# A change to a kernel

A Trainium2 kernel in raw Bass. Each change is traced through the code before it is run; then its result is given, and at the end why.

## The inputs

The reference program's inputs, by name, type and shape:

~~~text
x: float32 [16, 256, 256]
ctx_1024: float32 [16, 256, 256]
L0_attn_Wqkv: float32 [256, 768]
L0_attn_Wproj: float32 [256, 256]
L0_attn_lambda_q1: float32 [128]
L0_attn_lambda_k1: float32 [128]
L0_attn_lambda_q2: float32 [128]
L0_attn_lambda_k2: float32 [128]
L0_xattn_w_q: float32 [256, 256]
L0_xattn_w_k: float32 [256, 256]
L0_xattn_w_v: float32 [256, 256]
L0_xattn_w_o: float32 [256, 256]
L0_xattn_b_o: float32 [256]
L0_ffn_sg_w: float32 [512, 256]
L0_ffn_su_w: float32 [512, 256]
L0_ffn_sd_w: float32 [256, 512]
L0_ffn_router_w: float32 [8, 256]
L0_ffn_routing_bias: float32 [8]
L0_ffn_wg: float32 [8, 512, 256]
L0_ffn_wu: float32 [8, 512, 256]
L0_ffn_wd: float32 [8, 256, 512]
L1_attn_in_proj_w: float32 [1288, 256]
L1_attn_conv_w: float32 [768, 1, 4]
L1_attn_conv_b: float32 [768]
L1_attn_norm_w: float32 [512]
L1_attn_out_proj_w: float32 [256, 512]
L1_attn_dt_bias: float32 [8]
L1_attn_A_log: float32 [8]
L1_attn_D_param: float32 [8]
L1_xattn_Wq: float32 [256, 256]
L1_xattn_bq: float32 [256]
L1_xattn_Wk: float32 [256, 256]
L1_xattn_bk: float32 [256]
L1_xattn_Wv: float32 [256, 256]
L1_xattn_bv: float32 [256]
L1_xattn_Wo: float32 [256, 256]
L1_xattn_bo: float32 [256]
L1_ffn_wi_w: float32 [1024, 256]
L1_ffn_wo_w: float32 [256, 1024]
L1_ffn_lora_As: float32 [8, 16, 256]
L1_ffn_lora_Bs: float32 [8, 1024, 16]
L1_ffn_top_k_indices: int32 [2]
L1_ffn_top_k_values: float32 [2]
~~~

## The kernel

This version passes the check below. Parts that the changes do not touch are left out, as marked.

~~~python
import math
from contextlib import ExitStack
import numpy as np
import concourse.bass as bass
import concourse.mybir as mybir
from concourse.alu_op_type import AluOpType as ALU
ACT = mybir.ActivationFunctionType
AX = mybir.AxisListType
F32 = mybir.dt.float32
F32R = mybir.dt.float32r
BF16 = mybir.dt.bfloat16
I32 = mybir.dt.int32
U32 = mybir.dt.uint32
P = 128
B = 16
S = 256
D = 256
QT = S // P
KT = D // P
HD = 16
EPS = 1e-5
LAMBDA_INIT = 0.8 - 0.6 * math.exp(-0.3)
MASKED = -1e30
class Step:
    def __init__(self, j, c, count=B):
        self.j, self.c, self.count = j, c, count
    def at(self, d=0):
        return self.j * 2 + (self.c + d)
    def nth(self, d=0):
        return self.j + (self.c + d) // 2
    def parity(self, d=0):
        return (self.c + d) % 2
    def has(self, d):
        return not isinstance(self.j, int) or 0 <= self.at(d) < self.count
    def done(self, d=0):
        if isinstance(self.j, int):
            return min(max(self.at(d) + 1, 0), self.count)
        return self.at(d) + 1
def batches(eng, body, first, last, peel_head, peel_tail, count=B):
    lo, hi = first + peel_head, last + 1 - peel_tail
    pairs = (hi - lo) // 2
    for t in range(first, lo):
        body(Step(0, t, count))
    with eng.Fori(0, pairs) as j:
        body(Step(j, lo, count))
        body(Step(j, lo + 1, count))
    for t in range(lo + 2 * pairs, last + 1):
        body(Step(0, t, count))
def product3(pe, out, a, b, start, stop, **kw):
# ... lines 50 to 55 stand in the diff
        self.numbers = []
    def sb(self, name, shape, dt=F32):
        return self.stack.enter_context(self.nc.sbuf_tensor(f"{self.stage}_{name}", shape, dt))
    def ps(self, name, shape=(P, 512), dt=F32):
        return self.stack.enter_context(self.nc.psum_tensor(f"{self.stage}_{name}", list(shape), dt))
    def sem(self, name):
        semaphore = self.stack.enter_context(self.nc.semaphore(f"{self.stage}_{name}"))
        self.numbers.append(semaphore.num)
        return semaphore
    def sems(self, name, n=2):
        return [self.sem(f"{name}{i}") for i in range(n)]
    def block(self):
        self.stack.callback(self.clear_semaphores)
        return self.stack.enter_context(self.nc.Block())
    def clear_semaphores(self):
        with self.nc.Block() as block:
            @block.gpsimd
            def _(pool):
                first = last = None
                for number in sorted(self.numbers):
                    if first is None or number != last + 1:
                        if first is not None:
                            pool.sem_clear(range(first, last + 1))
                        first = number
                    last = number
                pool.sem_clear(range(first, last + 1))
class Lasting:
    def __init__(self, nc, stack, a):
# ... lines 84 to 90 stand in the diff
        self.stored = {stage: m.sems(f"stored_{stage}_") for stage in ("self", "cross", "moee", "ssm", "causal")}
        self.tables_there = m.sem("tables_there")
    def load_constants(self, sp, loaded):
        sp.dma_start(self.identb[:], self.a["identb"]).then_inc(loaded, 16)
        sp.dma_start(self.mask[:], self.a["mask"]).then_inc(loaded, 16)
        sp.dma_start(self.ones[:], self.a["ones"]).then_inc(loaded, 16)
    def wait_stored(self, eng, stage, count=B):
        for p in range(2):
            eng.wait_ge(self.stored[stage][p], (count + 1 - p) // 2 * 16)
class RowNorm:
    def __init__(self, m, x_in, x_out, y_done, y_out):
        self.m, self.y_done = m, y_done
        self.x_rows = x_in.rearrange("(b q p) d -> b p q d", q=QT, p=P)
        self.o_rows = x_out.rearrange("(b q p) d -> b p q d", q=QT, p=P)
        self.x_res = [m.sb(f"x_res{i}", [P, QT, D]) for i in range(2)]
        self.y_out = y_out
        self.r, self.stats, self.mv = m.sb("r", [P, QT, D]), m.sb("stats", [P, QT, 6]), m.sb("mv", [P, QT, 2])
        self.gate, self.var_eps, self.rstd = m.sb("gate", [P, 1]), m.sb("var_eps", [P, QT]), m.sb("rstd", [P, QT])
        self.neg_half = m.sb("neg_half", [P, QT])
        self.half_set = m.sem("half_set")
        self.res_loaded, self.stored = m.sems("res_loaded"), m.sems("stored")
        self.r_ready, self.stat_ready, self.mean_ready, self.eps_ready = (
            m.sem("r_ready"), m.sem("stat_ready"), m.sem("mean_ready"), m.sem("eps_ready"))
        self.rstd_ready, self.out_ready = m.sem("rstd_ready"), m.sem("out_ready")
    def load(self, sp, st, d):
        p = st.parity(d)
        if st.has(d - 2):
            sp.wait_ge(self.r_ready, st.done(d - 2))
        sp.dma_start(self.x_res[p][:], self.x_rows[st.at(d)]).then_inc(self.res_loaded[p], 16)
    def store(self, sp, st, d):
        sp.wait_ge(self.out_ready, st.done(d))
        sp.dma_start(self.o_rows[st.at(d)], self.y_out[st.parity(d)][:]).then_inc(self.stored[st.parity(d)], 16)
    def all_stored(self, sp):
        for p in range(2):
            sp.wait_ge(self.stored[p], B // 2 * 16)
    def residual(self, dve, st, d, banks, row_scale=None):
        n, p = st.done(d), st.parity(d)
        dve.wait_ge(self.y_done, n)
        dve.wait_ge(self.res_loaded[p], (st.nth(d) + 1) * 16)
        if st.has(d - 1):
            dve.wait_ge(self.out_ready, st.done(d - 1))
        for q in range(QT):
            if row_scale is None:
                last = dve.tensor_tensor(self.r[:, q, :], banks[q], self.x_res[p][:, q, :], ALU.add)
            else:
                last = dve.scalar_tensor_tensor(self.r[:, q, :], banks[q], row_scale[:, q:q + 1],
                                                self.x_res[p][:, q, :], ALU.mult, ALU.add)
        last.then_inc(self.r_ready, 1)
    def moments(self, dve, st, d):
        n = st.done(d)
        dve.wait_ge(self.r_ready, n)
        for q in range(QT):
# ... lines 143 to 171 left out
def cross_attention(nc, stage, x_in, x_out, ctx_t, biases, has_qkv_bias, causal, place_ahead, there, lasting, before,
                    ahead, kept=None):
    H, PAIRS = 16, 8
    TERMS = 3 * HD
    HALF = P // 2
# ... lines 177 to 179 left out
    with ExitStack() as stack:
        m = Memory(nc, stack, stage)
        w_hi = m.sb("w_hi", [P, 4, KT, D], F32R)
        w_lo = m.sb("w_lo", [P, 4, KT, D], F32R)
        ident, identb, mask, ones = lasting.ident, lasting.identb, lasting.mask, lasting.ones
# ... lines 185 to 218 left out
        max_ps = [m.ps(f"max_ps{i}", (P, 2, 512)) for i in range(2)]
# ... lines 220 to 222 left out
        qk_dram = [nc.dram_tensor(f"{stage}_qk{i}", (2, TERMS, H * S), F32, kind="Internal").ap()
# ... lines 224 to 259 left out
        def _(sp):
# ... lines 261 to 267 left out
            def load_stack(st, tile):
# ... lines 269 to 271 left out
                for ab in range(2):
                    h0 = 8 * tile + 4 * ab
                    sp.dma_start(stacks[p][ab * HALF:ab * HALF + TERMS, :, 4 * tile:4 * tile + 4, :].bitcast(F32),
                                 qk_dram[p][:, :, h0 * S:(h0 + 4) * S].rearrange("w r (h s) -> r w h s", s=S)
                                 ).then_inc(stacked[tile][p], 16)
            def save(st, which, hi, both, split, hi_ready, lo_ready, saved):
                rows = qk_dram[st.parity(3)][which].rearrange("(t e) (h c) -> (e h) t c", e=HD, c=2 * S)
                parts = split[:].rearrange("p l k s -> p l (k s)").bitcast(F32)
                sp.wait_ge(hi_ready, st.done(3))
                sp.dma_start(rows[:, hi, :], parts[:, 0, :]).then_inc(saved, 16)
                sp.wait_ge(lo_ready, st.done(3))
                sp.dma_start(rows[:, both:both + 2, :], parts).then_inc(saved, 16)
# ... lines 284 to 310 left out
        def _(pe):
# ... lines 312 to 321 left out
            def project(w, hi, lo, done):
                for f in range(KT):
                    for k in range(KT):
                        cols = slice(f * P, (f + 1) * P)
# ... lines 326 to 329 left out
            def rows_product(w, hi, lo, done):
                for q in range(QT):
                    for k in range(KT):
                        cols = slice(q * P, (q + 1) * P)
# ... lines 334 to 338 left out
                pe.wait_ge(xlo_ready, st.done(3))
                if not st.has(2):
                    pe.wait_ge(w_hi_ready, 1)
                    pe.wait_ge(w_lo_ready, 1)
                project(0, x_hi, x_lo, q_done)
            def project_k(st):
                if st.has(-2):
                    pe.wait_ge(r_ready, st.done(-2))
                elif st.has(1):
                    pe.wait_ge(v_kept, st.done(1))
                elif st.has(2):
                    pe.wait_ge(q_kept, st.done(2))
                pe.wait_ge(chi_ready, st.done(3))
                pe.wait_ge(clo_ready, st.done(3))
                if not st.has(2):
                    pe.wait_ge(k_hi_ready, 1)
                    pe.wait_ge(k_lo_ready, 1)
                project(1, c_hi[st.parity(3)], c_lo[st.parity(3)], k_done)
            def project_v(st):
                if st.has(2):
                    pe.wait_ge(q_kept, st.done(2))
                else:
                    pe.wait_ge(r_ready, st.done(-3))
                rows_product(2, c_hi[st.parity(1)], c_lo[st.parity(1)], v_done)
            def output(st):
                if st.has(1):
                    pe.wait_ge(v_kept, st.done(1))
                elif st.has(-3):
                    pe.wait_ge(r_ready, st.done(-3))
                pe.wait_ge(ohi_ready, 2 * st.done(-2))
                pe.wait_ge(olo_ready, 2 * st.done(-2))
                rows_product(3, o_hi, o_lo, y_done)
            def transpose_max(st, d, tile):
                p = st.parity(d)
                pe.wait_ge(max_kept, st.at(d) * PAIRS + 4 * tile + 4)
                pe.transpose(max_ps[1][0:H, 0, 0:P], neg_max[p][:, tile].rearrange("p a c q -> p (a c q)"),
                             ident[:]).then_inc(maxT_done, 1)
            def max_scores(st, i):
                p, (tile, par, a, col) = st.parity(1), place(i)
                if i % 4 == 0:
                    pe.wait_ge(stacked[tile][p], (st.nth(1) + 1) * 2 * 16)
                n = st.at(1) * PAIRS + i
                if i >= 2 or st.has(0):
                    pe.wait_ge(max_kept, n - 1)
                if i == 1 and st.has(0):
                    pe.wait_ge(maxT_kept, 2 * st.done(0))
                if i == 5:
                    pe.wait_ge(maxT_kept, 2 * st.at(1) + 1)
                for q in range(QT):
                    keys = P if causal and q == 0 else S
                    for ab in range(2):
                        at = slice(ab * HALF, ab * HALF + TERMS)
                        last = pe.matmul(max_ps[i % 2][:, ab, q * S:q * S + keys],
# ... lines 392 to 401 stand in the diff
                if i % 4 == 0:
                    pe.wait_ge(row_loaded[tile][p], (st.nth(0) + 1) * 32)
                n = st.at(0) * PAIRS + i
                if i >= 1 or st.has(-1):
                    pe.wait_ge(prob_ready, n)
                for j, k in enumerate((1, 0)):
                    first_q = P if causal and k == 1 else 0
                    for ab in range(2):
                        at = slice(ab * HALF, ab * HALF + TERMS + 1)
                        last = pe.matmul(score_ps[:, ab, j * S + first_q:(j + 1) * S],
                                         k_stack[p][at, col, k * P:(k + 1) * P], q_stack[p][at, col, first_q:],
                                         start=True, stop=True, skip_group_check=causal)
                last.then_inc(score_done, 1)
            def weighted(st, d, g):
                p, tile, par = st.parity(d), g // 2, g % 2
                pe.wait_ge(prob_masked if causal else prob_ready, st.at(d) * PAIRS + 2 * g + 2)
                if g == 0:
                    pe.wait_ge(v_padded, 2 * st.done(d))
                if par == 0 and (tile or st.has(d - 1)):
                    pe.wait_ge(comb_ready, st.at(d) * 2 + tile)
                for part in range(4):
                    k = part % 2
                    first_q = P if causal and k == 1 else 0
                    cols = slice((1 - k) * S + first_q, (2 - k) * S)
                    for quad in range(4):
                        rows = slice(32 * quad, 32 * quad + 32)
                        if part < 2:
                            lhs = v_pad[p][:, k, tile * 4 + quad, par, :, :].rearrange("p a e -> p (a e)")
                            out0 = 0
                        else:
                            lhs, out0 = ones[:, par, :], S
                        last = pe.matmul(out_ps[rows, out0 + first_q:out0 + S], lhs,
                                         probs[g][:, quad % 2, quad // 2, cols],
                                         start=(par == 0 and part == 0),
                                         stop=(par == 1 and part == 3), skip_group_check=True)
                last.then_inc(pv_done, 1)
            def body(st):
                for i in range(PAIRS):
                    if st.has(0):
                        scores(st, i)
                    if st.has(1):
                        max_scores(st, i)
                    if i == 0 and st.has(0):
                        transpose_max(st, 0, 1)
                    if i == 4 and st.has(1):
                        transpose_max(st, 1, 0)
                    if i == 5 and st.has(3):
                        transpose_x(st)
                    if i == 1 and st.has(-1):
                        weighted(st, -1, 3)
                    if i in (3, 5, 7) and st.has(0):
                        weighted(st, 0, i // 2 - 1)
                    if i == 0 and st.has(1):
# ... lines 455 to 464 left out
        def _(act):
# ... lines 466 to 486 left out
            def keep_max(st, d, tile):
# ... lines 488 to 490 left out
                nc.scalar.activation(max_row[:, tile, :], max_ps[1][0:H, 0, 0:P], ACT.Identity
                                     ).then_inc(maxT_kept, 1)
            def load_row(st, d, tile):
                p = st.parity(d)
                act.wait_ge(maxT_kept, st.at(d) * 2 + tile + 1)
                for ab in range(2):
                    at = ab * HALF + TERMS
                    row = q_stack[p][at:at + 1, tile * 4:(tile + 1) * 4, :].bitcast(F32)
                    act.dma_start(row.rearrange("o c (q t) -> o (c q) t", q=QT),
                                  max_row[ab * 8:(ab + 1) * 8, tile, :].bitcast(F32)
# ... lines 501 to 565 left out
        def _(dve):
# ... lines 567 to 579 left out
            def take_max(st, i):
# ... lines 581 to 584 left out
                bank = max_ps[i % 2]
                if causal:
                    dve.tensor_reduce(neg_max[p][:, tile, :, col % 4, 0:1], bank[:, :, 0:P], AX.X, ALU.max, negate=True)
                    last = dve.tensor_reduce(neg_max[p][:, tile, :, col % 4, 1:2], bank[:, :, S:2 * S], AX.X, ALU.max,
                                             negate=True)
                else:
                    last = dve.tensor_reduce(neg_max[p][:, tile, :, col % 4, :],
                                             bank[:].rearrange("p a (q k) -> p a q k", q=QT),
# ... lines 593 to 643 left out
        def _(pool):
# ... lines 645 to 665 left out
            def mask_probs(st, i):
                pool.wait_ge(prob_ready, st.at(0) * PAIRS + i + 1)
                diagonal = probs[i // 2][:, i % 2, :, P:3 * P].rearrange("p a (j t) -> p a j t", t=P)
                pool.sem_inc(inputs_there, 1)
                pool.affine_select(diagonal, diagonal, [[0, 2], [0, 2], [1, P]], ALU.is_ge, zero, base=0,
# ... lines 671 to 722 left out
def self_attention(nc, stage, x_in, x_out, weights, w_out, lambdas, coef_parts, lambda_init, lasting, aside, ahead):
    H, PAIRS, TILES, JQ, JK, GROUPS = 32, 16, 4, 32, 8, 8
    TERMS = 3 * HD
    HALF = P // 2
# ... lines 727 to 730 left out
    with ExitStack() as stack:
        m = Memory(nc, stack, stage)
# ... lines 733 to 743 left out
        ident, identb, mask, ones = lasting.ident, lasting.identb, lasting.mask, lasting.ones
# ... lines 745 to 781 left out
        max_ps = [m.ps(f"max_ps{i}", (P, 2, 512)) for i in range(2)]
# ... lines 783 to 818 left out
        def rows_of(ab, n):
            return slice(ab * HALF, ab * HALF + n)
# ... lines 821 to 825 left out
        def _(sp):
# ... lines 827 to 844 left out
            def load_queries(st, ab):
                p = st.parity(2)
                if st.has(1):
                    sp.wait_ge(max_done, st.at(1) * PAIRS + 2 + 2 * ab)
                sp.dma_start(q_raw[p][rows_of(ab, TERMS)].rearrange("r j t -> r (j t)").bitcast(F32),
                             q_dram[p][ab]).then_inc(landed[p], 16)
            sp.wait_ge(zeroed, FILLS)
            def body(st):
# ... lines 853 to 859 left out
                if st.has(2):
                    sp.wait_ge(saved, st.done(2) * SAVES)
                    for ab in range(2):
                        sp.dma_start(k_raw[p2][rows_of(ab, TERMS)].rearrange("r j t -> r (j t)").bitcast(F32),
                                     k_dram[p2][ab]).then_inc(landed[p2], 16)
# ... lines 865 to 885 left out
        def _(pe):
# ... lines 887 to 902 left out
            def features(f0, n, done):
                for f in range(n):
                    for k in range(KT):
                        cols = slice((f0 + f) * P, (f0 + f + 1) * P)
# ... lines 907 to 909 left out
            def rows_product(width, a_hi, a_lo, tiles, rhs, done):
                for q in range(QT):
                    for k in range(tiles):
                        cols = slice(q * P, (q + 1) * P)
# ... lines 914 to 916 left out
            def project_q(st, part):
                if part == 0:
                    if st.has(-1):
                        pe.wait_ge(r_ready, st.done(-1))
                    pe.wait_ge(xhi_ready, st.done(3))
                    pe.wait_ge(xlo_ready, st.done(3))
                else:
                    pe.wait_ge(q_kept, 2 * st.done(3) - 1)
                features(2 * part, 2, q_done)
            def project_k(st):
                pe.wait_ge(q_kept, 2 * st.done(3))
                features(4, 1, k_done)
            def project_v(st):
                pe.wait_ge(k_kept, st.done(3))
                rows_product(P, x_hi, x_lo, KT,
                             lambda k: (w_hi[:, k, 2 * D + P:], w_lo[:, k, 2 * D + P:]), v_done)
            def output_1(st):
                if not st.has(-1):
                    pe.wait_ge(w_lo_ready, 2)
                if st.has(3):
                    pe.wait_ge(v_kept, st.done(3))
                elif st.has(-1):
                    pe.wait_ge(r_ready, st.done(-1))
                pe.wait_ge(ohi_ready, TILES * st.done(0))
                pe.wait_ge(olo_ready, TILES * st.done(0))
                rows_product(D, o_hi, o_lo, TILES, lambda k: (wo_hi[:, k, :], wo_lo[:, k, :]), y1_done)
            def output_2(st):
                if st.has(3):
                    pe.wait_ge(xlo_ready, st.done(3))
                pe.wait_ge(yhi_ready, st.done(-1))
                pe.wait_ge(ylo_ready, st.done(-1))
                rows_product(D, y_hi, y_lo, QT,
                             lambda k: (wo_hi[:, TILES + k, :], wo_lo[:, TILES + k, :]), y_done)
            def transpose_max(st, d, tile):
                pe.wait_ge(max_kept, st.at(d) * PAIRS + 4 * tile + 4)
                pe.transpose(max_ps[1][0:2 * GROUPS, 0, 0:P], neg_max[:, tile].rearrange("p a c q -> p (a c q)"),
                             ident[:]).then_inc(maxT_done, 1)
            def max_scores(st, i):
                p, (tile, par, a, c) = st.parity(1), place(i)
                if i == 0:
                    pe.wait_ge(k_sorted, st.done(1))
                if i % 4 == 0:
                    pe.wait_ge(q_sorted[tile], st.done(1))
                n = st.at(1) * PAIRS + i
                if i >= 2 or st.has(0):
                    pe.wait_ge(max_kept, n - 1)
                if i % 4 == 1 and (i > 1 or st.has(0)):
                    pe.wait_ge(maxT_kept, st.at(1) * TILES + tile)
                for q in range(QT):
                    for ab in range(2):
                        rows = rows_of(ab, TERMS)
                        last = pe.matmul(max_ps[i % 2][:, ab, q * S:q * S + (q + 1) * P],
# ... lines 969 to 978 stand in the diff
                if i % 4 == 0:
                    pe.wait_ge(row_loaded[tile][p], (st.nth(d) + 1) * 16)
                if i >= 1 or st.has(d - 1):
                    pe.wait_ge(prob_ready, st.at(d) * PAIRS + i)
                for j, k in enumerate((1, 0)):
                    for ab in range(2):
                        rows = rows_of(ab, TERMS + 1)
                        last = pe.matmul(score_ps[:, ab, j * S + k * P:(j + 1) * S],
                                         k_stack[p][rows, tile, k * P:(k + 1) * P], q_stack[rows, 4 * tile + c, k * P:],
                                         start=True, stop=True, skip_group_check=True)
                last.then_inc(score_done, 1)
            def weighted(st, d, g):
                p, tile, par = st.parity(d), g // 2, g % 2
                pe.wait_ge(prob_masked, st.at(d) * PAIRS + 2 * g + 2)
                if g == 0:
                    pe.wait_ge(v_padded, 2 * st.done(d))
                if par == 0 and (tile or st.has(d - 1)):
                    pe.wait_ge(comb_ready, st.at(d) * TILES + tile)
                for part in range(4):
                    k = part % 2
                    first_q = P if k == 1 else 0
                    cols = slice((1 - k) * S + first_q, (2 - k) * S)
                    for quad in range(4):
                        rows = slice(32 * quad, 32 * quad + 32)
                        if part < 2:
                            lhs = v_pad[p][:, 2 * (4 * (quad // 2) + tile) + k, par, :, :].rearrange("p a e -> p (a e)")
                            out0 = 0
                        else:
                            lhs, out0 = ones[:, par, :], S
                        last = pe.matmul(out_ps[rows, out0 + first_q:out0 + S], lhs,
                                         probs[g % 4][:, quad % 2, quad // 2, cols],
                                         start=(par == 0 and part == 0),
                                         stop=(par == 1 and part == 3), skip_group_check=True)
                last.then_inc(pv_done, 1)
            def body(st):
                for i in range(PAIRS):
                    d, pair = now(st, i)
                    if st.has(d):
                        scores(st, d, pair)
                    if st.has(1):
                        max_scores(st, i)
                    if i == 0 and st.has(0):
                        transpose_max(st, 0, 3)
                    if i in (4, 8, 12) and st.has(1):
                        transpose_max(st, 1, i // 4 - 1)
                    if i in (1, 3, 5, 7, 9) and st.has(0):
                        weighted(st, 0, i // 2 + 3)
                    if i in (11, 13, 15) and st.has(1):
                        weighted(st, 1, i // 2 - 5)
                    if st.has(3):
                        if i == 0:
                            transpose_x(st)
# ... lines 1031 to 1042 left out
        def _(act):
            act.wait_ge(lam_step, 2)
            nc.scalar.activation(lam_exp[:], lam_sum[:], ACT.Exp).then_inc(lam_exp_ready, 1)
            def keep_max(st, d, tile):
# ... lines 1047 to 1049 left out
                nc.scalar.activation(max_row[:, tile, :], max_ps[1][0:2 * GROUPS, 0, 0:P], ACT.Identity
                                     ).then_inc(maxT_kept, 1)
            def load_row(st, d, tile):
                p = st.parity(d)
                act.wait_ge(maxT_kept, st.at(d) * TILES + tile + 1)
                rows = q_stack[TERMS:HALF + TERMS + 1:HALF, 4 * tile:4 * tile + 4, :].bitcast(F32)
                act.dma_start(rows.rearrange("a c (q t) -> a (c q) t", q=QT),
# ... lines 1057 to 1160 left out
        def _(dve):
# ... lines 1162 to 1192 left out
            def take_max(st, i):
# ... lines 1194 to 1197 left out
                bank = max_ps[i % 2]
                dve.tensor_reduce(neg_max[:, tile, :, c, 0:1], bank[:, :, 0:P], AX.X, ALU.max, negate=True)
                dve.tensor_reduce(neg_max[:, tile, :, c, 1:2], bank[:, :, S:2 * S], AX.X, ALU.max,
# ... lines 1201 to 1252 left out
        def _(pool):
# ... lines 1254 to 1262 left out
            def mask_probs(st, d, i):
                pool.wait_ge(prob_ready, st.at(d) * PAIRS + i + 1)
                diagonal = probs[i // 2 % 4][:, i % 2, :, P:3 * P].rearrange("p a (j t) -> p a j t", t=P)
                pool.sem_inc(inputs_there, 1)
                pool.affine_select(diagonal, diagonal, [[0, 2], [0, 2], [1, P]], ALU.is_ge, zero, base=0,
# ... lines 1268 to 1303 left out
            def split_q(st, part):
                pool.wait_ge(qhi_ready, 2 * st.done(3) - 1 + part)
                at = slice(2 * part, 2 * part + 2)
# ... lines 1307 to 1375 left out
def expert_tiles(nc, stage, x_kept, x_tiles, y_tiles, slot, weight, experts_in, experts_out,
# ... lines 1377 to 1382 left out
    with ExitStack() as stack:
        m = Memory(nc, stack, stage)
        x_tok = x_kept[:].rearrange("p b q d -> p (b q) d")
        ident, (table, rw, bias) = lasting.ident, routing
        before, ones = table[:, 0:P], table[:, P:2 * P]
# ... lines 1388 to 1396 left out
        rest, both, own, mine, place, total = e_low, e_mag, low, hit, key, (den, mag)
# ... lines 1398 to 1402 left out
        tiles, start = m.sb("tiles", [P, NE]), m.sb("start", [P, NE])
        past, count = m.sb("past", [P, ROUTED, NE]), m.sb("count", [P, ROUTED])
        tile_expert = m.sb("tile_expert", [P, ALL_TILES + 1])
        row = [m.sb(f"row{i}", [P, 2], U32) for i in range(2)]
# ... lines 1407 to 1491 left out
        def _(pe):
# ... lines 1493 to 1536 left out
            def expand(st, f):
# ... lines 1538 to 1544 left out
                for name, bank, cols in (("g", g_ps[f], gate_cols), ("u", u_ps[f], up_cols)):
                    for j in range(2):
                        for k in range(KT):
                            last = product3(pe, bank[:, j * TILE:(j + 1) * TILE],
# ... lines 1549 to 1552 left out
            def contract(st, f):
# ... lines 1554 to 1565 left out
                for q in range(TQ):
                    cols = slice(q * P, (q + 1) * P)
                    for j in range(2):
                        at = slice((2 * f + j) * D, (2 * f + j + 1) * D)
                        last = product3(pe, y_ps[p][:, q * D:(q + 1) * D],
                                        (h_hi[p][f][:, j, cols], h_lo[p][f][:, j, cols]),
                                        (out_hi[w][:, at], out_lo[w][:, at]),
                                        f == 0 and q == 0 and j == 0, f == PAIRS - 1 and j == 1, skip_group_check=True)
# ... lines 1574 to 1659 left out
        def _(dve):
# ... lines 1661 to 1665 left out
            by_token = lambda t: t[:].unsqueeze(2).broadcast_to([P, NT, NE])
            by_expert = lambda ap: ap.unsqueeze(1).broadcast_to([P, NT, NE])
# ... lines 1668 to 1708 left out
            def start_experts(src):
                chosen = src[:, NT - 1, :]
                then(dve.tensor_tensor(over[:], chosen.unsqueeze(2).broadcast_to([P, NE, DEPTH]),
                                       steps.unsqueeze(1).broadcast_to([P, NE, DEPTH]), ALU.is_gt))
# ... lines 1713 to 1732 left out
            def name_tiles(end):
                then(dve.tensor_tensor(past[:], end[:].unsqueeze(1).broadcast_to([P, ROUTED, NE]),
                                       tile_no.unsqueeze(2).broadcast_to([P, ROUTED, NE]), ALU.is_le))
# ... lines 1736 to 1884 left out
def state_space(nc, stage, y_tiles, slot, weight, routed_loaded, x_out, w_all, conv_w, conv_b, norm_w, w_out, dt_bias,
                a_log, d_cols, tri, lasting, w_loaded,
                ahead):
    N_IN, NH, HP, FT = 1288, 8, 64, 4
# ... lines 1889 to 1891 left out
    UNITS = ("B", "C", "x0", "x1", "x2", "dt", "x3", "z0", "z1", "z2", "z3")
    HALF = 6
# ... lines 1894 to 1897 left out
    with ExitStack() as stack:
        m = Memory(nc, stack, stage)
# ... lines 1900 to 1908 left out
        upto, gmask, one = triang[:, 0, :], triang[:, 0:3, :], triang[:, 1, 0:1]
        after, one_r = m.sb("after", [P, P], F32R), m.sb("one_r", [P, P], F32R)
# ... lines 1911 to 1956 left out
        steps_ready, turned = m.sem("steps_ready"), m.sem("turned")
# ... lines 1958 to 2003 left out
        def _(pe):
# ... lines 2005 to 2026 left out
            def project(n, i):
# ... lines 2028 to 2030 left out
                hi, lo, bank = x_hi[jp % 2], x_lo[jp % 2], in_ps[k % 2]
# ... lines 2032 to 2037 left out
                cols, out = ((slice(DT0, N_IN), bank[0:NH, :]) if name == "dt" else
                             (slice(COLUMN[name] * P, (COLUMN[name] + 1) * P), bank[:]))
# ... lines 2040 to 2043 left out
            def turn_steps(n):
# ... lines 2045 to 2047 left out
                bank = in_ps[(len(UNITS) * jp + UNITS.index("dt")) % 2]
                pe.wait_ge(steps_ready, jp + 1)
                for q in range(2 * QT):
                    last = pe.transpose(bank[:, q * NH:(q + 1) * NH], steps[:, q * P:(q + 1) * P], ident[0:NH, 0:NH])
                last.then_inc(turned, 1)
# ... lines 2053 to 2081 left out
            def to_rows(b):
                pe.wait_ge(silu_ready, 3 * (b // 2) + 3)
                for q in range(QT):
                    if b:
                        pe.wait_ge(decay_ready, 6 * b - 1 + q)
                    for f in range(FT):
                        cols = slice((b % 2 * QT + q) * P, (b % 2 * QT + q + 1) * P)
                        last = pe.transpose(e_ps[q][:, f * P:(f + 1) * P], xs[:, b // 2 % 2, f, cols], ident[:])
                    last.then_inc(rows_done, 1)
            def mix(n, blk):
# ... lines 2092 to 2097 left out
                for f in range(2):
                    for half in range(2):
                        h = 4 * blk + 2 * f + half
                        rows, cols = slice(half * HP, (half + 1) * HP), slice(h * HP, (h + 1) * HP)
                        out = y_ps[blk][rows, f * S:(f + 1) * S]
                        kw = dict(skip_group_check=True)
# ... lines 2104 to 2107 left out
            def output(b):
# ... lines 2109 to 2116 left out
                for q in range(QT):
                    cols = slice(q * P, (q + 1) * P)
                    for f in range(FT):
                        last = product3(pe, xT_ps[:, q * D:(q + 1) * D], (y_hi[:, f, cols], y_lo[:, f, cols]),
                                        (wo_hi[:, f, :], wo_lo[:, f, :]), f == 0, f == FT - 1)
                        if q == 0:
                            t, f0 = f // 2, f % 2 * 2
                            for g in (f0, f0 + 1):
                                one_sum = pe.matmul(g_ps[:, 448 + t:449 + t], square[:, g, t * P:(t + 1) * P], one,
                                                    start=g == 0, stop=g == FT - 1, skip_group_check=True)
# ... lines 2127 to 2184 left out
        def _(act):
# ... lines 2186 to 2196 left out
            def copy_steps(n):
# ... lines 2198 to 2201 left out
                if jp:
                    act.wait_ge(turned, jp)
# ... lines 2204 to 2355 left out
        def matrices(eng, n, u, ready):
            eng.wait_ge(decay_ready, 6 * n + u + 1)
            eng.wait_ge(gm_ready, n + 1)
            eng.tensor_tensor(mat[:, u, :, :], mat[:, u, :, :],
                              gm[:, u // 2, :].unsqueeze(1).broadcast_to([P, 4, P]), ALU.mult).then_inc(ready, 1)
        @block.vector
        def _(dve):
# ... lines 2363 to 2376 left out
            def spread(ap):
                return ap.unsqueeze(2).broadcast_to([P, NH, HP])
# ... lines 2379 to 2419 left out
            def time_steps(n):
# ... lines 2421 to 2423 left out
                bank = in_ps[(len(UNITS) * jp + UNITS.index("dt")) % 2]
                dve.wait_ge(turned, jp + 1)
                if jp:
                    dve.wait_ge(dt_ready, jp)
                dve.tensor_tensor(v[:], bank[:, 0:2 * QT * NH].rearrange("p (q h) -> p q h", h=NH),
                                  bias[:].unsqueeze(1).broadcast_to([P, 2 * QT, NH]), ALU.add).then_inc(v_ready, 1)
            def exponent_terms(n):
# ... lines 2431 to 2437 left out
                dve.tensor_tensor(a[:], dt[:], aneg[:].unsqueeze(1).broadcast_to([P, 2 * QT, NH]),
# ... lines 2439 to 2446 left out
            def high_terms(b):
                if b:
                    dve.wait_ge(e_done, 6 * b)
                for q in range(QT):
                    dve.tensor_tensor(rhs_hi[:, q, :, :], upto.unsqueeze(1).broadcast_to([P, NH, P]),
                                      a_hi[:, b % 2 * QT + q, :].bitcast(F32).unsqueeze(2).broadcast_to([P, NH, P]),
# ... lines 2453 to 2588 left out
        def _(pool):
# ... lines 2590 to 2625 left out
            def low_terms(b, q):
# ... lines 2627 to 2630 left out
                pool.tensor_tensor(rhs_lo[:, q, :, :], upto.unsqueeze(1).broadcast_to([P, NH, P]),
                                   a_lo[:, b % 2 * QT + q, :].bitcast(F32).unsqueeze(2).broadcast_to([P, NH, P]),
                                   ALU.mult).then_inc(rlo_ready, 1)
            def split_y(n, half):
                if half == 0:
# ... lines 2636 to 2638 left out
                f = slice(2 * half, 2 * half + 2)
# ... lines 2640 to 2690 left out
class FeedForwardInputs:
    F, FT, RANK = 1024, 8, 16
    def __init__(self, nc, stack, a):
        m = Memory(nc, stack, "given")
# ... lines 2695 to 2713 left out
def lora_feed_forward(nc, stage, x_in, x_out, given, lasting):
# ... lines 2715 to 2717 left out
    TERMS = 3 * SPAN
    BLOCKS = 2 * KT
    with ExitStack() as stack:
        m = Memory(nc, stack, stage)
# ... lines 2722 to 2761 left out
        def block_of(n):
            return n // 2, slice(n % 2 * 512, n % 2 * 512 + 512)
# ... lines 2764 to 2778 left out
        def _(pe):
# ... lines 2780 to 2786 left out
            rows, signed = (t[:].rearrange("p t k r -> p (t k r)") for t in pick)
            for d in range(KT):
                last = pe.matmul(u_ps[:, d * TERMS:(d + 1) * TERMS], a_in[:, d * P:(d + 1) * P], rows,
# ... lines 2790 to 2818 left out
            def expand(st, f):
# ... lines 2820 to 2827 left out
                for j in range(2):
                    cols = slice((2 * f + j) * P, (2 * f + j + 1) * P)
                    for k in range(KT):
                        last = product3(pe, z_ps[f][:, j * S:(j + 1) * S],
                                        (wm_hi[:, k, cols], wm_lo[:, k, cols]),
                                        (x_hi[p][:, k, :], x_lo[p][:, k, :]), j == 0 and k == 0, j == 1 and k == KT - 1,
                                        skip_group_check=True)
                last.then_inc(z_done, 1)
            def add_delta(st, f):
# ... lines 2837 to 2842 left out
                for j in range(2):
                    cols = slice((2 * f + j) * P, (2 * f + j + 1) * P)
                    last = pe.matmul(z_ps[f][:, j * S:(j + 1) * S], b_terms[:, cols], u_terms[p][:],
                                     start=False, stop=True, skip_group_check=True)
                last.then_inc(delta_done, 1)
            def contract(st, d, f):
# ... lines 2849 to 2856 left out
                for q in range(QT):
                    cols = slice(q * P, (q + 1) * P)
# ... lines 2859 to 2945 left out
        def _(dve):
# ... lines 2947 to 2972 left out
            def lower_b():
                dve.wait_ge(bhi_ready, 1)
                third = slice(2 * SPAN, TERMS)
                for f in range(2):
                    cols = slice(f * 512, (f + 1) * 512)
# ... lines 2978 to 2980 left out
            def lower_u(st, d):
                p, second = st.parity(d), slice(SPAN, 2 * SPAN)
# ... lines 2983 to 3031 left out
                        lower_wo(f)
                    if st.has(0):
                        n = st.at(0) * PAIRS + f
                        pool.wait_ge(ghi_ready, n + 1)
                        g_free(pool, st, f)
                        pool.tensor_tensor(g_lo[f][:].rearrange("p j s -> p (j s)"), g_full[f % 2][:],
                                           g_hi[f][:].bitcast(F32).rearrange("p j s -> p (j s)"),
                                           ALU.subtract).then_inc(glo_ready, 1)
                    if f < 2 and st.has(0) and not st.has(-1):
                        lower_wo(f + 2)
                    if f == 2 and st.has(-1):
                        norm.inverse_root(pool, st, -1)
            run(pool, body)
def decoder(nc, a, out):
    rows = B * S
    mid = [nc.dram_tensor(f"mid{i}", (rows, D), F32, kind="Internal").ap() for i in range(3)]
    x_tiles = nc.dram_tensor("x_tiles", (ALL_TILES * TILE, D), F32, kind="Internal").ap()
    with ExitStack() as stack:
        slots_filled = stack.enter_context(nc.semaphore("slots_filled"))
        swdge = [stack.enter_context(nc.semaphore(f"swdge_{n}"))
                 for n in ("first0", "first1", "second0", "second1", "scattered", "gathered0", "gathered1", "gathered2")]
        slots = x_tiles[SHARED * TILE:, :].rearrange("(b r) d -> b (r d)", b=B).rearrange("b (p c) -> b p c", p=P)
        lasting = Lasting(nc, stack, a)
        context = a["ctx_t"][0].rearrange("(k p) s -> p k s", p=P)
        ahead_of_use = Memory(nc, stack, "ahead")
        front = ahead_of_use.sb("front", [P, KT * STATE_IN])
        cross_there, shared_there, state_there, causal_there = (
            ahead_of_use.sem(name) for name in ("cross_there", "shared_there", "state_there", "causal_there"))
        def cross_ahead(sp):
            sp.dma_start(attention_weights(front[:]), a["cross0_w"]).then_inc(cross_there, 16)
            sp.dma_start(first_context(front[:]), context).then_inc(cross_there, 16)
        def fill_slots(sp, st):
            sp.dma_start(slots[st.at(0)], a["zeros"]).then_inc(slots_filled, 16)
        self_attention(nc, "self", a["x"], mid[0], a["self_w"], a["self_wo"], a["lambdas"], a["coef_parts"],
                       LAMBDA_INIT, lasting, fill_slots, cross_ahead)
        back = ahead_of_use.sb("back", [P, 2 * KT * FF + FF // P * D])
        cross_experts_and_state_space(nc, mid[0], x_tiles, mid[1], slots_filled, swdge, front[:], back[:], cross_there,
                                      shared_there, state_there, causal_there, lasting, a)
        given = FeedForwardInputs(nc, stack, a)
        cross_attention(nc, "causal", mid[1], mid[2], a["ctx_t"], a["cross1_b"], True, True, back[:], causal_there,
                        lasting, "ssm", given.load)
        lora_feed_forward(nc, "ffn", mid[2], out, given, lasting)
def layout(inputs):
    g = {k: np.asarray(v) for k, v in inputs.items()}
    def kmajor(w):
        return w.reshape(-1, P, w.shape[1]).transpose(1, 0, 2)
    def columns(v):
        return v.reshape(-1, P).T
    def expert(*parts):
        return np.concatenate([kmajor(w.T).reshape(P, -1) for w in parts], axis=1)
    i = np.arange(P)
    a = {}
    a["x"] = g["x"].reshape(B * S, D)
# ... lines 3085 to 3093 stand in the diff
    a["tri"] = np.stack([upto, one, upto, 1 - upto, one], 1)
    w_proj = g["L0_attn_Wproj"]
    quad, pair, feature = i // 32, (i % 32) // HD, i % HD
    f, kf = np.arange(2 * D), np.arange(P)
    self_order = np.concatenate([(4 * (f % 8) + f // P) * HD + (f % P) // 8, 2 * D + (kf % 8) * HD + kf // 8,
                                 2 * D + P + kf])
    a["self_w"] = kmajor(g["L0_attn_Wqkv"][:, self_order])
    a["self_wo"] = np.stack([w_proj[(8 * (quad // 2) + 2 * t + quad % 2) * HD + feature] for t in range(4)]
                            + [w_proj[P * q + i] for q in range(QT)], 1)
    a["lambdas"] = np.stack([g["L0_attn_lambda_" + n] for n in ("q1", "k1", "q2", "k2")])
    a["coef_parts"] = np.stack([(1 - LAMBDA_INIT) * (pair == 0), -(1 - LAMBDA_INIT) * (pair == 1)],
                               1).astype(np.float32)
    f = np.arange(D)
    qk_order = (2 * (f % 8) + f // P) * HD + (f % P) // 8
    def cross_weights(q, k, v, o):
        return np.stack([kmajor(q[:, qk_order]), kmajor(k[:, qk_order]), kmajor(v), kmajor(o)], 1)
    a["cross0_w"] = cross_weights(*(g["L0_xattn_w_" + n].T for n in "qkvo"))
    b_o = g["L0_xattn_b_o"]
    a["cross0_b"] = np.stack([np.zeros_like(b_o), b_o])
    a["cross1_w"] = cross_weights(*(g["L1_xattn_W" + n].T for n in "qkvo"))
    a["cross1_b"] = np.stack([g["L1_xattn_bv"], g["L1_xattn_bo"]])
    a["cross1_cols"] = np.concatenate([columns(g["L1_xattn_bq"][qk_order]), columns(g["L1_xattn_bk"][qk_order])], 1)
    a["router"] = kmajor(g["L0_ffn_router_w"].T)
    a["router_bias"] = g["L0_ffn_routing_bias"]
    a["experts_in"] = np.concatenate([expert(g["L0_ffn_sg_w"], g["L0_ffn_su_w"])]
                                     + [expert(g["L0_ffn_wg"][e], g["L0_ffn_wu"][e]) for e in range(NE)], 0)
    a["experts_out"] = np.concatenate([expert(g["L0_ffn_sd_w"])] + [expert(g["L0_ffn_wd"][e]) for e in range(NE)], 0)
    tables = np.zeros((P, 4 * P), np.float32)
    tables[:, 0:P] = i[:, None] < i[None, :]
    tables[:, P:2 * P] = 1
    tables[:, 2 * P:2 * P + NE] = NE - np.arange(NE)
    tables[:, 2 * P + NE:2 * P + NE + DEPTH] = TILE * np.arange(DEPTH)
    tables[:, 2 * P + NE + DEPTH:2 * P + NE + DEPTH + ROUTED] = np.arange(ROUTED)
    tables[:, 3 * P] = i
    a["moe_tables"] = tables
    a["ssm_w"] = kmajor(g["L1_attn_in_proj_w"].T)
    a["conv_w"] = g["L1_attn_conv_w"].reshape(-1, P, 4).transpose(1, 0, 2)
    a["conv_b"] = columns(g["L1_attn_conv_b"])
    a["norm_w"] = columns(g["L1_attn_norm_w"])
    a["ssm_wo"] = kmajor(g["L1_attn_out_proj_w"].T)
    a["dt_bias"], a["a_log"] = g["L1_attn_dt_bias"], g["L1_attn_A_log"]
    a["d_cols"] = columns(np.repeat(g["L1_attn_D_param"], 64))
    a["wi"] = kmajor(g["L1_ffn_wi_w"].T)
    a["wo"] = kmajor(g["L1_ffn_wo_w"].T)
    a["lora_a"] = g["L1_ffn_lora_As"].reshape(P, D)
    a["lora_b"] = g["L1_ffn_lora_Bs"].transpose(0, 2, 1).reshape(P, -1)
    a["top_idx"], a["top_val"] = g["L1_ffn_top_k_indices"], g["L1_ffn_top_k_values"]
    a["expert_of_row"] = (i // 16).astype(np.float32)[:, None]
    same_rank = (i[:, None] % 16 == np.arange(16)[None, :]).astype(np.float32)
    a["rank_of_row"] = np.broadcast_to(same_rank[:, None], (P, 3, 16))
    return {k: np.ascontiguousarray(v) for k, v in a.items()}
def kernel(**inputs):
# ... lines 3146 to 3155 left out
~~~

## The check

Each version is built for the chip and then run in the instruction-level simulator with its race detector on. The run must end, and the outputs must be finite and agree with the reference within bounds. A version can fail by a data race, a semaphore race, a deadlock, NaN or inf, wrong values, a read of memory that it has not written, or a refusal by the build. The simulator fills memory that was never written with NaN and refuses most reads of bytes that still belong to an earlier tile.

## Change 1, to the kernel above

~~~diff
--- before.py
+++ after.py
@@ -50,6 +50,12 @@
     pe.matmul(out, a[0], b[0], start=start, stop=False, **kw)
     pe.matmul(out, a[0], b[1], start=False, stop=False, **kw)
     return pe.matmul(out, a[1], b[0], start=False, stop=stop, **kw)
+def mask_half(pe, bank, identb, mask, ab, step):
+    rows, first = slice(ab * P // 2, (ab + 1) * P // 2), (ab ^ step) * P // 2
+    diagonal = bank.rearrange("p (j t) -> p j t", t=P)[:, 0::3, first:]
+    return pe.matmul(diagonal, identb[rows, step, :],
+                     mask[rows, step, first:].unsqueeze(1).broadcast_to([P // 2, 2, P - first]),
+                     start=False, stop=True, skip_group_check=True)
 class Memory:
     def __init__(self, nc, stack, stage):
         self.nc, self.stack, self.stage = nc, stack, stage
@@ -84,7 +90,7 @@
         m = Memory(nc, stack, "lasting")
         self.a = a
         self.ident = m.sb("ident", [P, P])
-        self.identb = m.sb("identb", [P, P], BF16)
+        self.identb = m.sb("identb", [P, 2, P], BF16)
         self.mask = m.sb("mask", [P, 2, P], BF16)
         self.ones = m.sb("ones", [P, 2, 32])
         self.y_out = [m.sb(f"y_out{i}", [P, QT, D]) for i in range(2)]
@@ -392,10 +398,9 @@
                                          q_stack[p][at, col, q * P:(q + 1) * P], k_stack[p][at, col, 0:keys],
                                          start=not causal or q == 0, stop=True, skip_group_check=True)
                 if causal:
-                    for ab in range(2):
-                        diagonal = max_ps[i % 2][:, ab, :].rearrange("p (j t) -> p j t", t=P)[:, 0::3, :]
-                        last = pe.matmul(diagonal, identb[:], mask[:, 1, :].unsqueeze(1).broadcast_to([P, 2, P]),
-                                         start=False, stop=True, skip_group_check=True)
+                    for step in range(2):
+                        for ab in range(2):
+                            last = mask_half(pe, max_ps[i % 2][:, ab, :], identb, mask, ab, step)
                 last.then_inc(max_done, 1)
             def scores(st, i):
                 p, (tile, par, a, col) = st.parity(0), place(i)
@@ -969,10 +974,9 @@
                                          q_stack[rows, 4 * tile + c, q * P:(q + 1) * P],
                                          k_stack[p][rows, tile, 0:(q + 1) * P],
                                          start=q == 0, stop=True, skip_group_check=True)
-                for ab in range(2):
-                    diagonal = max_ps[i % 2][:, ab, :].rearrange("p (j t) -> p j t", t=P)[:, 0::3, :]
-                    last = pe.matmul(diagonal, identb[:], mask[:, 1, :].unsqueeze(1).broadcast_to([P, 2, P]),
-                                     start=False, stop=True, skip_group_check=True)
+                for step in range(2):
+                    for ab in range(2):
+                        last = mask_half(pe, max_ps[i % 2][:, ab, :], identb, mask, ab, step)
                 last.then_inc(max_done, 1)
             def scores(st, d, i):
                 p, (tile, par, a, c) = st.parity(d), place(i)
@@ -3085,9 +3089,10 @@
     a["ctx_t"] = g["ctx_1024"].transpose(0, 2, 1)
     a["zeros"] = np.zeros((P, ROUTED * TILE // B * D // P), np.float32)
     a["ident"] = np.eye(P, dtype=np.float32)
-    a["identb"] = np.eye(P).astype(mybir.dt.np(BF16))
+    turned = lambda rows: np.stack([rows, np.roll(rows, P // 2, 0)], 1).astype(mybir.dt.np(BF16))
+    a["identb"] = turned(np.eye(P))
     masked = np.where(i[:, None] > i[None, :], MASKED, 0.0)
-    a["mask"] = np.stack([masked, masked.T], 1).astype(mybir.dt.np(BF16))
+    a["mask"] = turned(masked.T)
     a["ones"] = np.broadcast_to(np.repeat(np.eye(2), HD, axis=1), (P, 2, 2 * HD)).astype(np.float32)
     upto = (i[:, None] <= i[None, :]).astype(np.float32)
     one = np.ones((P, P), np.float32)
~~~

### Trace

1. The hunks, in order.
   - A new helper `mask_half` issues one matmul with 64 contraction rows.
   - `identb` grows from `[P, P]` to `[P, 2, P]` BF16, which is 256 more bytes per partition.
   - In `cross_attention`, the causal branch of `max_scores` turns two mask matmuls into four, written to banks `max_ps[i % 2][:, ab, :]`. `max_done` is still raised once, on `last`.
   - `self_attention` gets the same replacement.
   - In `layout`, `turned` builds both arrays. `a["identb"]` becomes 128x2x128, and `a["mask"]` keeps its shape with new contents.

2. Host tables. `turned(rows)` gives slot 0 = `rows[p]` and slot 1 = `rows[(p - 64) % 128]`, because `np.roll(rows, 64, 0)` moves row 0 to row 64. So `identb[p,0,:]` is the unit vector e_p. `identb[p,1,:]` is e_(p+64) for p below 64 and e_(p-64) for p from 64 up. `mask` uses the same permutation of `masked.T`. `masked[i,j]` is -1e30 for i > j, so `masked.T[m,n]` is -1e30 for n > m: key index beyond query index. Both operands of one product are rolled together, so a contraction row that selects output row m carries mask row m.

3. Does every output row get its mask exactly once in each bank? The four calls by hand:
   - step 0, ab 0: rows 0:64, `first` = 0. Output rows 0..63 receive mask rows 0..63 over columns 0..127.
   - step 0, ab 1: rows 64:128, `first` = 64. Output rows 64..127 receive mask rows 64..127 over columns 64..127.
   - step 1, ab 0: rows 0:64 hold source rows 64..127, `first` = (0^1)*64 = 64.
   - step 1, ab 1: rows 64:128 hold source rows 0..63, `first` = 0.

   Bank 0 gets the 0..63 rows at step 0 and the 64..127 rows at step 1; bank 1 gets them the other way round. Each bank is covered once. For m at least 64, n > m means n > 64, so dropping columns 0..63 loses only zeros. Precedence is right as well: `(ab ^ step) * P // 2` gives 0 or 64.

4. Shapes. `bank.rearrange("p (j t) -> p j t", t=P)` makes [128,4,128]. `[:, 0::3, first:]` picks j = 0 and 3, giving [128,2,128] or [128,2,64]. The moving operand is [64,128-first], then unsqueezed and broadcast to [64,2,128-first]. The stationary operand is [64,128]. Output columns number 256 or 128, inside one bank of 512 fp32. Both inputs are BF16 and start at partition 0 or 64 together. The output starts at partition 0 with all 128 columns of the array. The Trainium skill's TensorE page lists 0/32/64/96 as row positions, so 64 rows at 0 or 64 are legal.

5. Do the accumulated additions land on set bits? In the self stage, q = 0 with `start=q==0` clears the bank and writes columns 0:128. Then q = 1 without start writes 256:512, whose bits are clear, so it overwrites and sets them. The diagonal blocks are 0:128 and 384:512, both set. In the causal stage `keys` is 128 for q = 0 and 256 for q = 1, giving the same columns. All four mask products use `start=False`, so none clears anything. Zeros are added to the unaffected rows; -1e30 times 0 is 0, so no NaN arises. Every entry n > m gets one -1e30.

6. Could two row tiles now write one bank at once? The skill's PSUM page warns that TensorE writes from different row tiles into one bank collide. The score products use `at = slice(ab * HALF, ab * HALF + TERMS)`, rows 0:48 or 64:112, and write bank `ab`. The mask products use `rows = slice(ab * P // 2, (ab + 1) * P // 2)` and also write bank `ab`. Call (0,0) is lower rows into bank 0, (0,1) upper rows into bank 1, (1,0) lower into bank 0, (1,1) upper into bank 1. The second step never sends the other half's rows into a bank; rolling the tables serves exactly that. Within a bank everything uses one row tile and goes in program order.

7. Neighbours that use all the rows: `transpose_max` writes `max_ps[1][..., 0, 0:P]` with K = 128. At i = 4 it follows `max_scores(4)`, which is in `max_ps[0]`. The last writer of `max_ps[1]` was i = 3, and `pe.wait_ge(max_kept, st.at(d) * PAIRS + 4 * tile + 4)` requires that pair to be consumed. The following i = 5 waits for `maxT_kept` before writing. At i = 0, tile 1 (causal) or 3 (self), the previous batch's last pair in `max_ps[1]` is likewise covered by `max_kept`, and i = 1 waits for `maxT_kept`. The next `scores` goes to `score_ps`, another tensor. No overlap opens here.

8. Is one increment on the last matmul enough? `last` is (step 1, ab 1) with 256 columns; the one before it is (step 1, ab 0) with 128. The TensorE page says matmuls complete in program order, also across row tiles, and that a single increment on the last one is sound. So `max_done` covers both banks before `take_max` reads `bank[:, :, 0:P]` and `bank[:, :, S:2 * S]`. The count per pair stays 1, so thresholds such as `st.at(1) * PAIRS + 2 + 2 * ab` hold.

9. First trip and reuse: pair 0 and pair 1 fill `max_ps[0]` and `max_ps[1]`. Pair 2 waits `max_kept` at n - 1 = 1, so pair 0's banks have been read before all its products, the four mask ones included. A middle trip, batch 5 pair 7 of the causal stage, waits 46 for the release of pair index 45; the last trip behaves the same.

10. Who writes the new bytes? `sp.dma_start(self.identb[:], self.a["identb"])` covers the whole [128,2,128] tile from a DRAM array of equal shape, still as one increment of 16. The wait of PE on `loaded` and the declaration of inputs in `kernel` stand in lines left out. The transfer count does not change, so its thresholds do not either.

11. Other readers of the changed tables: old `mask[:, 0, :]` held `masked`, and old `identb[:]` was two-dimensional. In the printed code both appear only in the replaced lines; `scores` has no mask product, and the masking of probabilities is by `affine_select`. Transposes use `ident`. Left-out parts could hold another reader, which cannot be checked. The 256-byte growth is small and no SBUF total can be formed.

12. Weighing: no fault follows from the printed lines. The riskiest new access is the step 1 product with its rolled rows; `rows, first = slice(ab * P // 2, (ab + 1) * P // 2), (ab ^ step) * P // 2` keeps row half and bank equal, and the roll in `turned` keeps the values right. What remains is an unseen reader of the old tables or a tight SBUF. The forecast is that the version passes.

Verdict before the run: it passes the check (chance of passing: 91 in 100).

### Result

The version passed the check. It also gave the right result on a Trainium2 chip.

## Why change 1 passed

A near version failed with a data race:

~~~text
PsumBankConflict: PSUM bank conflict (core 0): PE WRITE(self_max_ps0) and the earlier PE WRITE(self_max_ps0) both use PSUM bank 1, partitions 0-31, and nothing orders them: the earlier instruction is PE instruction #98 and engine PE is only synchronized with PE instructions through #92. PSUM collision: two Tensor Engine matmuls from different row tiles (stationary operands at SBUF partitions 64 and 0, tiling mode 64x128) write the same PSUM bank quadrant (partitions 0-127 and 0-127) without ordering. The PE array runs different row tiles of one tiling mode concurrently; on trn2 this is NRT error 1004 (PSUM_COLLISION) at 4 or more fp32 columns per matmul and silently wrong sums at 1-2 columns [cut]
~~~

From that version to this one:

~~~diff
--- before.py
+++ after.py
@@ -51,8 +51,9 @@
     pe.matmul(out, a[0], b[1], start=False, stop=False, **kw)
     return pe.matmul(out, a[1], b[0], start=False, stop=stop, **kw)
-def mask_half(pe, bank, identb, mask, half):
-    rows, first = slice(half * P // 2, (half + 1) * P // 2), half * P // 2
+def mask_half(pe, bank, identb, mask, ab, step):
+    rows, first = slice(ab * P // 2, (ab + 1) * P // 2), (ab ^ step) * P // 2
     diagonal = bank.rearrange("p (j t) -> p j t", t=P)[:, 0::3, first:]
-    return pe.matmul(diagonal, identb[rows, :], mask[rows, 1, first:].unsqueeze(1).broadcast_to([P // 2, 2, P - first]),
+    return pe.matmul(diagonal, identb[rows, step, :],
+                     mask[rows, step, first:].unsqueeze(1).broadcast_to([P // 2, 2, P - first]),
                      start=False, stop=True, skip_group_check=True)
 class Memory:
@@ -90,5 +91,5 @@
         self.a = a
         self.ident = m.sb("ident", [P, P])
-        self.identb = m.sb("identb", [P, P], BF16)
+        self.identb = m.sb("identb", [P, 2, P], BF16)
         self.mask = m.sb("mask", [P, 2, P], BF16)
         self.ones = m.sb("ones", [P, 2, 32])
@@ -398,7 +399,7 @@
                                          start=not causal or q == 0, stop=True, skip_group_check=True)
                 if causal:
-                    for half in range(2):
+                    for step in range(2):
                         for ab in range(2):
-                            last = mask_half(pe, max_ps[i % 2][:, ab ^ half, :], identb, mask, ab)
+                            last = mask_half(pe, max_ps[i % 2][:, ab, :], identb, mask, ab, step)
                 last.then_inc(max_done, 1)
             def scores(st, i):
@@ -974,7 +975,7 @@
                                          k_stack[p][rows, tile, 0:(q + 1) * P],
                                          start=q == 0, stop=True, skip_group_check=True)
-                for half in range(2):
+                for step in range(2):
                     for ab in range(2):
-                        last = mask_half(pe, max_ps[i % 2][:, ab ^ half, :], identb, mask, ab)
+                        last = mask_half(pe, max_ps[i % 2][:, ab, :], identb, mask, ab, step)
                 last.then_inc(max_done, 1)
             def scores(st, d, i):
@@ -3089,7 +3090,8 @@
     a["zeros"] = np.zeros((P, ROUTED * TILE // B * D // P), np.float32)
     a["ident"] = np.eye(P, dtype=np.float32)
-    a["identb"] = np.eye(P).astype(mybir.dt.np(BF16))
+    turned = lambda rows: np.stack([rows, np.roll(rows, P // 2, 0)], 1).astype(mybir.dt.np(BF16))
+    a["identb"] = turned(np.eye(P))
     masked = np.where(i[:, None] > i[None, :], MASKED, 0.0)
-    a["mask"] = np.stack([masked, masked.T], 1).astype(mybir.dt.np(BF16))
+    a["mask"] = turned(masked.T)
     a["ones"] = np.broadcast_to(np.repeat(np.eye(2), HD, axis=1), (P, 2, 2 * HD)).astype(np.float32)
     upto = (i[:, None] <= i[None, :]).astype(np.float32)
~~~

The risk is two row tiles writing one bank. In `max_scores` the score products take `rows_of(ab, TERMS)`, starting at partition 0 or 64, and write bank `ab` of `max_ps[i % 2]`. With no wait or explicit drain between them, the 64-row mask products must stay on the same side. `rows, first = slice(ab * P // 2, (ab + 1) * P // 2), (ab ^ step) * P // 2`, called with `max_ps[i % 2][:, ab, :]`, does that. Within one pair's products each bank then has writes from one row tile only, in queue order. The other half of the mask arrives through `step`, since `turned` rolls the rows of `identb` and `mask` together.

The near version moved the bank instead: `max_ps[i % 2][:, ab ^ half, :]` with rows chosen by `ab`. At `half` = 1, partitions 0:64 write bank 1 of the pair and 64:128 write bank 0, each already written from the other row half with no wait between. The message says so: "stationary operands at SBUF partitions 64 and 0", both writing `self_max_ps0`. It does not name the two source calls; a score or first-step mask product against a second-step mask product is likely.

The deciding rule, in both the message and the skill's PSUM page, is that TensorE writes from different row tiles of one tiling mode into one bank and quadrant need ordering. The chip run of this version gave the right result; no chip run of the near version is shown.

The trace in hindsight. The forecast was right. Step 6 decided it by pairing row half with bank for the score products and all four mask products. Steps 2, 3 and 5 close the values: rolled tables, each output row masked once per bank, and set bits under both diagonal blocks. One detail of step 11 is false: it says that `mask[:, 0, :]` and `identb[:]` appear only in the replaced lines. The replaced lines read `mask[:, 1, :]`, no printed kernel line reads `mask[:, 0, :]`, and `self.identb[:]` also stands in `load_constants`, as the target of the load that step 10 covers. The conclusion that no other reader is printed stands. The recounts hold: 256 and 128 output columns, batch 5 pair 7 waiting for 46, and 256 more bytes. Step 10 rested on the left-out PE wait and input declaration, step 11 on left-out readers of the tables and an SBUF total that could not be formed; the pass settles these for the build and the simulated run. Step 7 did not trace the self stage's transposes at i = 8 and 12, which use the same wait form.

To carry over. When a full-height TensorE product is split into row halves, list for each PSUM bank the start partition of every stationary operand that writes it, the older neighbouring products included; two different row tiles of one tiling mode on one bank and quadrant need a wait or an explicit drain between them.
